# A change to a kernel

A Trainium2 kernel in raw Bass. Each change is traced through the code before it is run; then its result is given, and at the end why.

## The inputs

From the reference program:

~~~python
kernel_name = 'mk_gnn_ffn_d1_gnn_r8_6ff0ff'
~~~

The reference program's inputs, by name, type and shape:

~~~text
x: float32 [6250, 512]
src: int32 [100000]
dst: int32 [100000]
edge_attr_8: float32 [100000, 8]
L0_gnn_W: float32 [512, 512]
L0_gnn_b: float32 [512]
L0_gnn_w_att_src: float32 [8, 64]
L0_gnn_w_att_dst: float32 [8, 64]
L0_ffn_Wa: float32 [3, 160, 160]
L0_ffn_ba: float32 [3, 160]
L0_ffn_Ws: float32 [3, 160, 160]
L0_ffn_bs: float32 [3, 160]
~~~

## The kernel

This version passes the check below. Parts that the changes do not touch are left out, as marked.

~~~python
import math
from contextlib import ExitStack
import concourse.bass as bass
import numpy as np
from concourse import mybir
F32 = mybir.dt.float32
I32 = mybir.dt.int32
BF16 = mybir.dt.bfloat16
ALU = mybir.AluOpType
ACT = mybir.ActivationFunctionType
AX = mybir.AxisListType.X
P = 128
N, D, HEADS, E = 6250, 512, 8, 100000
# ... lines 14 to 17 left out
NODES = NODE_TILES * P
ROWS = NODES + P
NOWHERE = NODES
DC = D // P
HALF = D // 2 + HEADS // 2
ROW = 2 * HALF
GROUP = 7
GROUP_EDGES = P * GROUP
GROUPS = -(-E // GROUP_EDGES)
EDGE_TILES = GROUPS * GROUP
SLOTS = 6
EARLY_GROUPS = 2
# ... lines 30 to 42 stand in the diff
SAFE_WIDTH = 64.0
GE = 160
REM = GE - P
# ... lines 46 to 48 left out
OPS_AT = 16
PAIRS = OPS_AT + 18
COMBOS = [(0, 0), (0, 1), (1, 0), (1, 1)]
OUTS = 6
CHUNK = 4
CHUNKS = NODE_TILES // CHUNK
# ... lines 55 to 86 left out
def wait_alone(eng, semaphore, value, went_on):
    eng.wait_ge(semaphore, value)
    eng.sem_inc(went_on, 1)
# ... lines 90 to 93 left out
def split3(vector, wait, d, whole, hi, mid, lo, rest):
    vector.tensor_copy(hi, whole).then_inc(d["hi"], 1)
    wait(d["hi"], 1)
    vector.tensor_tensor(rest, whole, hi, ALU.subtract).then_inc(d["rest"], 1)
# ... lines 98 to 102 left out
    vector.tensor_copy(lo, rest).then_inc(d["lo"], 1)
def gather_group(pool, t, keep, g, freed=None):
    for j in range(GROUP):
        if freed is not None:
            freed(j)
        pool.indirect_dma_start(
            out=keep["gathered"][:, g % SLOTS, j, :], out_offset=None, in_=t["h"][:, :],
            in_offset=bass.IndirectOffsetOnAxis(ap=keep["src"][:, g, j:j + 1], axis=0)
        ).then_inc(keep["s_g"][g % SLOTS], 16)
def project(nc, top, banks, t, keep):
    with ExitStack() as ctx:
        def sb(name, shape, dt=F32):
            return ctx.enter_context(nc.sbuf_tensor(name, shape, dt))
        def sem(name):
            return top.enter_context(nc.semaphore(name))
# ... lines 118 to 130 left out
        zeros = sb("zeros", [P, ROW])
# ... lines 132 to 146 left out
        spread = sb("spread", [P, SPREAD])
        early = sb("early", [P, 2 * HEADS])
        late = sb("late", [P, 2 * HEADS])
# ... lines 150 to 155 left out
        rel = keep["rel"][:, :].rearrange("p (g j) -> p g j", j=GROUP)
        bases = keep["bases"]
        s_wt = sem("wt_loaded")
        s_bias, s_both, s_ident = sem("bias_loaded"), sem("w_both_loaded"), sem("ident_loaded")
        s_edges, s_dist, s_nodes = sem("edge_arrays_loaded"), sem("dist_loaded"), sem("node_no_loaded")
        s_w1, s_mlp = sem("w1_loaded"), sem("mlp_weights_loaded")
        s_part, s_zero, s_eps = sem("part_set"), sem("zeros_set"), sem("eps_set")
        s_ztab = sem("zeros_stored")
        s_x = [sem(f"x_loaded{i}") for i in range(X)]
        s_xT = [sem(f"xT_loaded{i}") for i in range(X)]
        s_out = [sem(f"hrow_stored{i}") for i in range(R)]
        s_ptab = [sem(f"parts_stored{i}") for i in range(2)]
        names = "mean wc centre squares std rstd h pre leak row prod esrc edst kept split chain turn reach w1".split()
        d = {k: sem("pro_" + k) for k in names}
# ... lines 170 to 172 left out
        with nc.Block() as block:
            @block.sync
            def _(sp):
# ... lines 176 to 196 left out
                sp.dma_start(w_both[:, :, :], t["w_both"]).then_inc(s_both, 16)
                load(2)
                sp.dma_start(keep["ident"][:, :], t["ident"]).then_inc(s_ident, 16)
# ... lines 200 to 205 stand in the diff
                    if u >= 3:
                        store(u - 3)
                    if u >= 5 and (u - 5) % BATCH == BATCH - 1:
                        store_parts((u - 5) // BATCH)
                    if u == 2:
                        for name in ("src", "dst"):
# ... lines 212 to 220 stand in the diff
                    if u == 6 + DIST_PIECES:
                        sp.dma_start(w1_raw[:, :, :], t["w1"]).then_inc(s_w1, 16)
                        sp.dma_start(w1_pick[:, :], t["w1_pick"]).then_inc(s_w1, 16)
# ... lines 224 to 226 left out
                        for name in ("b2", "b3", "countdown", "fold"):
                            sp.dma_start(keep[name][:, :], t[name]).then_inc(s_mlp, 16)
                        sp.dma_start(keep["digits"][:, :, :], t["digits"]).then_inc(s_mlp, 16)
# ... lines 230 to 237 stand in the diff
            def _(pool):
                nc.gpsimd.memset(part[:, :], 1.0 / D).then_inc(s_part, 1)
                nc.gpsimd.memset(eps[:, :], EPS).then_inc(s_eps, 1)
                nc.gpsimd.memset(zeros[:, :], 0.0).then_inc(s_zero, 1)
# ... lines 242 to 245 left out
                for n in range(NODE_TILES):
# ... lines 247 to 249 left out
                    pool.wait_ge(d["row"], n + 1)
                    for w in range(2):
# ... lines 252 to 258 stand in the diff
                    gather_group(pool, t, keep, g)
            @block.vector
            def _(dve):
# ... lines 262 to 264 left out
                def scale(n):
# ... lines 266 to 270 left out
                    nc.vector.scalar_tensor_tensor(
                        row_halves(hrow[:, n % R, :]), ps_h[n % B].rearrange("p (a d) -> p a d", a=2), rstd[:, n % X, :],
                        bias[:, :].rearrange("p (a d) -> p a d", a=2), ALU.mult, ALU.add).then_inc(d["pre"], 1)
# ... lines 274 to 278 left out
                def heads(n):
# ... lines 280 to 283 left out
                    nc.vector.tensor_reduce(keep["edst"][:, n * HEADS:(n + 1) * HEADS],
                                            prod[:, n % 2, 1, :].rearrange("p (h d) -> p h d", h=HEADS), AX,
                                            ALU.add).then_inc(d["edst"], 1)
                def split(b):
                    whole = keep["edst"][:, b * BATCH * HEADS:(b + 1) * BATCH * HEADS].rearrange("p (n h) -> p n h", h=HEADS)
                    hi, mid, lo = (parts3[:, b % 2, :, i, :] for i in range(3))
# ... lines 290 to 293 left out
                    nc.vector.tensor_copy(hi, whole).then_inc(d["split"], 1)
                    dve.wait_ge(d["split"], 5 * b + 1)
                    nc.vector.tensor_tensor(left, whole, hi, ALU.subtract).then_inc(d["split"], 1)
# ... lines 297 to 301 left out
                    nc.vector.tensor_copy(lo, left).then_inc(d["split"], 1)
                chained = 0
                def chain(ins):
                    nonlocal chained
                    chained += 1
                    ins.then_inc(d["chain"], 1)
                def after_chain():
                    dve.wait_ge(d["chain"], chained)
                def edges(step):
                    at = 2 * HEADS
# ... lines 312 to 314 left out
                        chain(nc.vector.tensor_copy(rel, keep["dst"][:, :, :]))
# ... lines 316 to 322 left out
                    elif step == 2:
                        after_chain()
                        chain(nc.vector.tensor_reduce(over[:, :], rel, AX, ALU.max))
                    elif step == 3:
                        chain(nc.vector.tensor_reduce(least[:, :], rel, AX, ALU.min))
                    elif step == 4:
                        after_chain()
                        chain(nc.vector.tensor_reduce(spread[:, at:at + 1], over[:, :], AX, ALU.max))
                        chain(nc.vector.tensor_reduce(spread[:, at + 1:at + 2], least[:, :], AX, ALU.min))
                        chain(nc.vector.tensor_reduce(spread[:, at + 2:at + 3], steps[:, :], AX, ALU.max))
                        chain(nc.vector.tensor_copy(spread[:, at + 3:at + 4], bases[:, 0:1]))
                        after_chain()
                        chain(nc.vector.tensor_tensor(over[:, 0:GROUPS - 1], over[:, 0:GROUPS - 1], steps[:, :],
                                                      ALU.subtract))
# ... lines 337 to 349 stand in the diff
                for c in range(DC):
                    dve.wait_ge(d["mean"], 1)
# ... lines 352 to 466 left out
def attend_any(nc, top, banks, t, keep, branch_semaphores):
    with ExitStack() as ctx:
        def sb(name, shape, dt=F32):
            return ctx.enter_context(nc.sbuf_tensor(name, shape, dt))
        def sem(name):
            branch_semaphores.append(top.enter_context(nc.semaphore(name)))
            return branch_semaphores[-1]
        before = sb("before", [P, P])
# ... lines 475 to 496 left out
        msg = sb("msg", [P, D])
        put_f = sb("put_f", [P, 1])
        zeros = sb("any_zeros", [P, ROW])
        maxima = sb("maxima", [P, NODE_TILES + 1, 2 * HEADS])
        src = keep["src"][:, :, :].rearrange("p g j -> p (g j)")
        dst = keep["dst"][:, :, :].rearrange("p g j -> p (g j)")
# ... lines 503 to 505 left out
        sums, weights = banks[3], banks[4]
        s_load, s_tables, s_blank, s_maxima = sem("edges_loaded"), sem("tables_set"), sem("zeros_blank"), sem("maxima_set")
        s_src, s_dst, s_dc, s_put = sem("src_idx_set"), sem("dst_idx_set"), sem("dcol_set"), sem("put_idx_set")
        s_pool_on = sem("pool_went_on")
# ... lines 510 to 512 left out
        done = {k: sem("any_" + k) for k in names}
        chain = "same earlier n_earlier put_f score e tile_max coef".split()
        s_chain = sem("any_chain")
        s_scaled = sem("any_scaled")
        with nc.Block() as block:
# ... lines 518 to 526 left out
            def _(pool):
                def gather(out, table, idx, semaphore):
                    pool.indirect_dma_start(out=out[:, :], out_offset=None, in_=table[:, :],
                                            in_offset=bass.IndirectOffsetOnAxis(ap=idx[:, :], axis=0)
                                            ).then_inc(semaphore, 16)
                def scatter(table, row, semaphore):
                    pool.indirect_dma_start(out=table[:, :],
                                            out_offset=bass.IndirectOffsetOnAxis(ap=put_idx[:, :], axis=0),
                                            in_=row[:, :], in_offset=None, bounds_check=ROWS - 1,
                                            oob_is_err=False).then_inc(semaphore, 16)
# ... lines 537 to 552 left out
            def _(dve):
# ... lines 554 to 561 left out
                for n in edge_turns(dve):
# ... lines 563 to 595 left out
                    for b in range(2):
                        last = nc.vector.tensor_tensor(
# ... lines 598 to 600 left out
                        if b == 0:
                            last.then_inc(done["masked"], 1)
                    last.then_inc(done["masked"], 1)
# ... lines 604 to 618 left out
                    nc.vector.tensor_tensor(wide(msg[:, :]), row_values(grow[:, :]), over_values(coef[:, :]), ALU.mult
                                            ).then_inc(done["msg"], 1)
                    dve.wait_ge(s_a, 16 * (n + 1))
                    nc.vector.tensor_tensor(row_values(arow[:, :]), row_values(arow[:, :]),
                                            over_values(exps[:, 0:HEADS]), ALU.mult).then_inc(s_scaled, 1)
                    nc.vector.tensor_tensor(row_heads(arow[:, :]), row_heads(arow[:, :]), by_half(exps[:, 0:HEADS]),
                                            ALU.mult).then_inc(s_scaled, 1)
                    dve.wait_ge(s_scaled, 2 * (n + 1))
                    dve.wait_ge(done["sums"], n + 1)
                    nc.vector.tensor_tensor(row_values(anew[:, :]), row_values(arow[:, :]), wide(sums[:, :]), ALU.add
                                            ).then_inc(done["anew"], 1)
                    nc.vector.tensor_tensor(row_heads(anew[:, :]), row_heads(arow[:, :]),
                                            by_half(weights[:, 0:HEADS]), ALU.add).then_inc(done["anew"], 1)
# ... lines 632 to 637 left out
            def _(pe):
                for n in edge_turns(pe):
# ... lines 640 to 643 left out
                    for h in range(HEADS):
                        k = h % (HEADS // 2)
                        last = nc.tensor.transpose(e_t[h // (HEADS // 2)][:, k * P:(k + 1) * P], e_wide[:, h, :],
                                                   keep["ident"][:, :])
                    last.then_inc(done["eT"], 1)
                    pe.wait_ge(done["msg"], n + 1)
                    nc.tensor.matmul(sums[:, :], same[:, :], msg[:, :], start=True, stop=True)
                    nc.tensor.matmul(weights[:, 0:HEADS], same[:, :], exps[:, HEADS:2 * HEADS], start=True,
                                     stop=True).then_inc(done["sums"], 1)
def attend_windows(nc, top, psum, t, keep, branch_semaphores):
    with ExitStack() as ctx:
        def sb(name, shape, dt=F32):
            return ctx.enter_context(nc.sbuf_tensor(name, shape, dt))
# ... lines 657 to 669 stand in the diff
        shift = sb("w_shift", [P, T, GROUP, HEADS])
# ... lines 671 to 682 stand in the diff
        wsum, stats, mean_var, std = keep["wsum"], keep["stats"], keep["mean_var"], keep["std"]
# ... lines 684 to 697 stand in the diff
            return member[:, g % M, j, :].bitcast(BF16).rearrange("p (c w) -> p c w", w=2)[:, :, 1]
        def rounds(lead, drain):
            for u in range(-lead, GROUPS + drain):
                yield u
        def stage(g, do):
            if 0 <= g < GROUPS:
                do(g)
        with nc.Block() as block:
            @block.sync
            def _(sp):
                def base_of(g):
                    return sp.value_load(keep["bases_int"][0:1, g:g + 1], min_val=0, max_val=NODES)
                def load_window(g):
                    base = base_of(g)
                    if g >= M:
                        sp.wait_ge(d["edge_dst"], g - M + 1)
                    sp.dma_start(window[:, g % M, :], t["shifts"][bass.ds(base, P), :]).then_inc(s_win[g % M], 16)
# ... lines 715 to 723 stand in the diff
                    for c in range(AHEAD):
                        rows = slice(c * CHUNK * P, (c + 1) * CHUNK * P)
# ... lines 726 to 753 stand in the diff
                    nc.vector.tensor_reduce(
                        at_dst[:, g % T, :, :], edge_dst(g).rearrange("p (j q c) -> p j c q", j=GROUP, q=3), AX, ALU.add
                    ).then_inc(d["at_dst"], 1)
                    dve.wait_ge(d["at_dst"], g + 1)
                    nc.vector.tensor_tensor(raised[:, :, :], at_dst[:, g % T, :, :], keep["reach"][:, 0:HEADS]
                                            .unsqueeze(1).to_broadcast([P, GROUP, HEADS]), ALU.add
                                            ).then_inc(d["raised"], 1)
                    dve.wait_ge(d["raised"], g + 1)
                    nc.vector.scalar_tensor_tensor(shift[:, g % T, :, :], raised[:, :, :], SLOPE, raised[:, :, :],
                                                   ALU.mult, ALU.max).then_inc(d["shift"], 1)
                def scores(g):
# ... lines 765 to 774 left out
                    if g >= T:
                        dve.wait_ge(d["ex"], g - T + 1)
                    nc.vector.tensor_tensor(diff[:, g % T, :, :], leaky[:, :, :], shift[:, g % T, :, :],
                                            ALU.subtract).then_inc(d["diff"], 1)
                def messages(g):
# ... lines 780 to 786 left out
                    for j in range(GROUP):
                        values = row_values(gathered[:, s, j, :])
                        nc.vector.tensor_tensor(
                            values, values, by_half(coef[:, j * HEADS:(j + 1) * HEADS]).unsqueeze(3)
                            .to_broadcast([P, 2, HEADS // 2, HD]), ALU.mult).then_inc(d["msg"], 1)
                def add_row(c, j):
# ... lines 793 to 802 left out
                    nc.vector.tensor_tensor(values, values, by_half(rsum[:, j, :]).unsqueeze(3)
                                            .to_broadcast([P, 2, HEADS // 2, HD]), ALU.mult).then_inc(fin["scaled"], 1)
                    dve.wait_ge(fin["scaled"], n + 1)
                    row = x[:, c, j, :].rearrange("p (a w) -> p a w", a=2)
                    nc.vector.tensor_tensor(row, row, row_halves(agg[:, j, :]), ALU.add).then_inc(fin["x1"], 1)
                    dve.wait_ge(fin["x1"], n + 1)
                    nc.vector.bn_stats(stats[:, j, :], x[:, c, j, :]).then_inc(fin["stats"], 1)
                def measure(c):
                    dve.wait_ge(fin["stats"], (c + 1) * CHUNK)
                    for j in range(CHUNK):
                        nc.vector.bn_aggr(mean_var[:, c, j, :], stats[:, j, :]).then_inc(fin["mean_var"], 1)
                def affine(c):
# ... lines 815 to 817 left out
                    nc.vector.scalar_tensor_tensor(offset[:, c, :], mean_var[:, c, :, 0], -1.0, rstd[:, c, :],
                                                   ALU.mult, ALU.mult).then_inc(fin["affine"], 1)
                    nc.vector.tensor_scalar_add(more[:, c, :], rstd[:, c, :], 1.0).then_inc(fin["affine"], 1)
                def front(u):
                    for c in range(AHEAD):
                        step = u - FRONT_ROUND - FRONT_STEP * c
# ... lines 824 to 826 left out
                            measure(c)
                        if step == 7:
# ... lines 829 to 844 stand in the diff
                    pe.wait_ge(d["member"], g + 1)
# ... lines 846 to 852 stand in the diff
                    pe.wait_ge(s_win[g % M], 16 * (g // M + 1))
                    if g >= 2:
# ... lines 855 to 861 stand in the diff
                        last = nc.tensor.matmul(sums_of(g)[:, a, :], member[:, g % M, j, :],
                                                gathered[:, g % S, j, a * HALF:(a + 1) * HALF], start=start, stop=stop)
                    return last
                def add_up(g):
# ... lines 866 to 889 stand in the diff
                    return nc.scalar.activation(out, in_, ACT.Copy)
                def exps(g):
                    act.wait_ge(d["diff"], g + 1)
                    nc.scalar.activation(rows_heads(gathered[:, g % S, :, :]), tiles_by_half(diff[:, g % T, :, :]),
                                         ACT.Exp).then_inc(d["ex"], 1)
                def turn_member(g):
# ... lines 896 to 907 stand in the diff
                        step = u - FRONT_ROUND - FRONT_STEP * c
                        if step == 5:
                            act.wait_ge(fin["mean_var"], (c + 1) * CHUNK)
                            nc.scalar.activation(std[:, c, :], mean_var[:, c, :, 1], ACT.Sqrt, bias=keep["eps"][:, 0:1]
                                                 ).then_inc(fin["std"], 1)
                        if step == 8:
                            act.wait_ge(fin["affine"], 2 * (c + 1))
                            for j in range(CHUNK):
# ... lines 916 to 918 left out
                copy(ident16[:, :], keep["ident"][:, :]).then_inc(s_i16, 1)
                for u in rounds(5, 2):
# ... lines 921 to 927 left out
def make_features(nc, dve, keep, spare, c, k):
    y, feats, flags, countdown, d = (keep[n] for n in ("y", "feats", "flags", "countdown", "d"))
    hits, best, first, ops_rest = (spare[n] for n in ("hits", "best", "first", "ops_rest"))
# ... lines 931 to 936 left out
    def spread(in_):
        return in_.unsqueeze(2).to_broadcast([P, k, 3, 2])
    codes = y[:, s, 0:k, X_OP_ADD:X_OP_SUB + 1]
    nc.vector.tensor_copy(ops(0), spread(codes)).then_inc(d["ops"], 1)
    for j in range(k):
        nc.vector.scalar_tensor_tensor(hits[:, j, :], y[:, s, j, 16:80], 0.5, countdown[:, :],
                                       ALU.is_gt, ALU.mult).then_inc(d["hits"], 1)
# ... lines 944 to 951 left out
    nc.vector.tensor_copy(ops(1), spread(ops_rest[:, 0:k, :])).then_inc(d["ops"], 1)
# ... lines 953 to 962 left out
    nc.vector.tensor_copy(ops(2), spread(ops_rest[:, 0:k, :])).then_inc(d["ops"], 1)
# ... lines 964 to 972 left out
def finish(nc, banks, t, keep, done):
    with ExitStack() as ctx:
        def sb(name, shape, dt=F32):
            return ctx.enter_context(nc.sbuf_tensor(f"{name}_after_{done}", shape, dt))
        C, X, A, R, F = CHUNK, X_SLOTS, AGG_SLOTS, OUT_SLOTS, 3
# ... lines 978 to 989 left out
        agg = [keep["agg_ahead"], from_ring(C, ROW)]
# ... lines 991 to 1000 left out
        ident16 = sb("fident16", [P, P], BF16)
# ... lines 1002 to 1023 left out
        s_i16, s_x, s_agg, s_out, d = (keep[n] for n in ("s_i16", "s_x", "s_agg", "s_out", "d"))
# ... lines 1025 to 1032 left out
        def rounds(lead, drain):
            return range(-lead, ALL + drain)
        def stage(c, do):
            if 0 <= c < ALL:
                do(c, size(c))
# ... lines 1038 to 1040 left out
        with nc.Block() as block:
            @block.sync
            def _(sp):
# ... lines 1044 to 1046 left out
                    rows = slice(c * C * P, (c * C + k) * P)
                    sp.dma_start(x(c)[:, 0:k, :], t["x"][rows, :].rearrange("(k p) n -> p k n", p=P)
                                 ).then_inc(s_x[c % X], 16)
# ... lines 1050 to 1055 stand in the diff
                def store(c, k):
                    sp.wait_ge(d["placed"], tiles(c + 1))
                    sp.wait_ge(d["tail"], TAIL_STEPS * (c + 1))
# ... lines 1059 to 1064 left out
                for c in rounds(4, 2):
                    front(c + 4, load_agg)
                    front(c + 4, load_x)
                    stage(c - 1, store)
# ... lines 1069 to 1071 left out
            def _(pool):
                def add_x(c, k):
                    pool.wait_ge(s_x[c % X], 16 * (c // X + 1))
                    for j in range(k):
                        pool.wait_ge(d["scaled"], tiles(c) + j + 1)
                        row = x(c)[:, j, :].rearrange("p (a w) -> p a w", a=2)
                        nc.gpsimd.tensor_tensor(row, row, row_halves(agg[c % A][:, j, :]), ALU.add).then_inc(d["x1"], 1)
                def choose(c, k):
# ... lines 1080 to 1083 left out
                    mark, add, sub = (flags[:, c % 2, 0:k, i] for i in range(3))
                    done = CHOOSE_STEPS * c
                    nc.gpsimd.tensor_tensor(picks[:, c % F, 0:k, 0], mark, add, ALU.mult).then_inc(d["choose"], 1)
                    nc.gpsimd.tensor_tensor(both[:, 0:k, 0], mark, sub, ALU.mult).then_inc(d["choose"], 1)
                    pool.wait_ge(d["choose"], done + 2)
                    nc.gpsimd.tensor_tensor(both[:, 0:k, 1], both[:, 0:k, 0], add, ALU.mult).then_inc(d["choose"], 1)
# ... lines 1090 to 1093 left out
                    nc.gpsimd.tensor_tensor(active[:, c % F, 0:k], picks[:, c % F, 0:k, 0], picks[:, c % F, 0:k, 1],
                                            ALU.add).then_inc(d["choose"], 1)
                    pool.wait_ge(d["choose"], done + 5)
                    nc.gpsimd.tensor_tensor(active2[:, c % F, 0:k], active[:, c % F, 0:k], active[:, c % F, 0:k],
                                            ALU.add).then_inc(d["choose"], 1)
# ... lines 1099 to 1160 left out
            def _(pe):
                def transpose(c, k):
                    pe.wait_ge(d["ops"], 5 * (c + 1))
                    pe.wait_ge(d["nibbles"], tiles(c + 1))
                    if c >= 1:
                        pe.wait_ge(d["featsT"], c)
                    for j in range(k):
                        last = nc.tensor.transpose(feats_t[0:PAIRS, j * P:(j + 1) * P], feats[:, c % 2, j, :],
                                                   ident16[:, :])
                    last.then_inc(d["feats_t"], 1)
# ... lines 1171 to 1184 left out
                def layer2_tiles(c, k):
                    w = k * P
                    for g in range(4):
                        part = slice(REM * g, REM * (g + 1))
                        last = nc.tensor.matmul(layer[g][:, 0:w], w2[part, 4 + g, :], h1[part, 4, 0:w], start=False,
                                                stop=True)
                    last.then_inc(d["mm2"], 1)
                    for g in range(4):
                        part = slice(REM * g, REM * (g + 1))
                        last = nc.tensor.matmul(layer[4][part, 0:w], w2[:, 8 + g, part], h1[:, g, 0:w], start=False,
# ... lines 1195 to 1206 left out
                def layer3_fold(c, k):
                    pe.wait_ge(d["outsT"], c + 1)
                    for j in range(k):
                        last = nc.tensor.matmul(y3[:, 8 * j:8 * j + 8], outsT[:, j * P:(j + 1) * P], fold[:, :],
# ... lines 1211 to 1319 left out
def program(nc, t):
    with ExitStack() as top:
        def sb(name, shape, dt=F32):
            return top.enter_context(nc.sbuf_tensor("k_" + name, shape, dt))
        keep = {
            "src": sb("src", [P, GROUPS, GROUP], I32),
            "dst": sb("dst", [P, GROUPS, GROUP], I32),
            "dist": sb("dist", [P, EDGE_TILES, HEADS]),
            "rel": sb("rel", [P, EDGE_TILES]),
            "bases": sb("bases", [P, GROUPS]),
# ... lines 1330 to 1339 left out
            "x_ahead": sb("x_ahead", [P, AHEAD, CHUNK, D]),
            "agg_ahead": sb("agg_ahead", [P, CHUNK, ROW]),
            "y": sb("y", [P, 2, CHUNK, HEAD]),
            "wsum": sb("wsum", [P, CHUNK, HEADS]),
            "stats": sb("fstats", [P, CHUNK, 6]),
            "mean_var": sb("fmean_var", [P, 2, CHUNK, 2]),
            "std": sb("fstd", [P, 2, CHUNK]),
            "rstd": sb("frstd", [P, 2, CHUNK]),
            "more": sb("more", [P, 2, CHUNK]),
            "offset": sb("offset", [P, 2, CHUNK]),
            "feats": sb("feats", [P, 2, CHUNK, PAIRS], BF16),
# ... lines 1351 to 1357 stand in the diff
        }
        psum = top.enter_context(nc.psum_tensor("bank", [P, 8, 512], F32))
        banks = [psum[:, i, :] for i in range(8)]
        t["h"] = nc.dram_tensor("table_h", (ROWS, ROW), F32).ap()
        t["agg"] = nc.dram_tensor("table_agg", (ROWS, ROW), F32).ap()
        t["maxima"] = nc.dram_tensor("table_maxima", (ROWS, 2 * HEADS), F32).ap()
        t["shifts"] = nc.dram_tensor("table_shifts", (ROWS, 3 * HEADS), BF16).ap()
# ... lines 1365 to 1371 stand in the diff
        names = ("wsum rsum scaled x1 stats mean_var std rstd affine y res ops nibbles best hits flags choose "
                 "feats_t featsT mm1 h1 mm2 h2 wide outsT y3 tail hot placed").split()
        keep["d"] = {k: sem("fin_" + k) for k in names}
        branch_semaphores = []
        keep["gathered"] = top.enter_context(nc.sbuf_tensor("gathered", [P, SLOTS, GROUP, ROW], F32))
# ... lines 1377 to 1381 left out
        with nc.Else():
            attend_windows(nc, top, psum, t, keep, branch_semaphores)
            finish(nc, banks, t, keep, AHEAD)
def layout(x, src, dst, edge_attr_8, L0_gnn_W, L0_gnn_b, L0_gnn_w_att_src, L0_gnn_w_att_dst,
# ... lines 1386 to 1414 left out
    for g, (net, pos) in enumerate(COMBOS):
        w, b = nets[net]
        last = slice(REM * g, REM * (g + 1))
        for part in range(3):
            rows = [(4 * part + pos, w[0][:, NIB_A]), (4 * part + 2 + pos, w[0][:, NIB_B]), (12 + part, b[0])]
            for i in range(3):
                at = OPS_AT + 6 * i + 2 * part
# ... lines 1422 to 1455 left out
~~~

## The check

Each version is built for the chip and then run in the instruction-level simulator with its race detector on. The run must end, and the outputs must be finite and agree with the reference within bounds. A version can fail by a data race, a semaphore race, a deadlock, NaN or inf, wrong values, a read of memory that it has not written, or a refusal by the build. The simulator fills memory that was never written with NaN and refuses most reads of bytes that still belong to an earlier tile. The race detector takes semaphore waits and drains, with what follows from them, as order. Queue order serves between TensorE's matmuls and transposes, except in the row-tile case below; on another engine it does not order a compute instruction's write after an earlier compute instruction's read, whatever the distance. It also counts as data races, when nothing orders them, two engines on one PSUM bank and 32-partition quadrant, reads included; two matmuls from different row tiles of one tiling mode into one bank and quadrant; and two Pool instructions in which different Q7 cores both read or both write the same 16 partitions, the cores being counted from each operand's start partition. A wait on an engine's compute instruction covers its earlier compute instructions. Most reads of SBUF or PSUM bytes last written under another tensor's name are refused, padding included.

## Change 1, to the kernel above

~~~diff
--- before.py
+++ after.py
@@ -30,13 +30,19 @@
 EARLY_TILES = 40
 BATCH = 7
 DIST_PIECES = 8
-MEASURES = 6
+MEASURES = 7
 AHEAD = 2
-READY = 60
-FRONT_ROUND = 68
+READY = 63
+FRONT_ROUND = 77
+REACH = 120
+COLS = REACH + 1
+SHARED = ((0, 64), (64, 96), (96, GROUPS))
+SHARED_ROUND = (68, 100)
+SHARED_BACK = (75, 107)
+LATE_CHUNK = 8
 FRONT_STEP = 12
 SPREAD = 2 * HEADS + MEASURES
-SPREAD_DONE = 20
+SPREAD_DONE = 21
 TINY = 1e-30
 FAR = 1 << 20
 LOWEST = -3e38
@@ -200,6 +206,7 @@
                 sp.wait_ge(s_zero, 1)
                 sp.dma_start(t["h"][NODES:ROWS, :], zeros[:, :]).then_inc(s_ztab, 16)
                 sp.dma_start(t["shifts"][NODES:ROWS, :], zeros[:, 0:3 * HEADS // 2].bitcast(BF16)).then_inc(s_ztab, 16)
+                sp.dma_start(t["agg"][0:1, :], zeros[0:1, :]).then_inc(s_ztab, 16)
                 for u in range(NODE_TILES + 3):
                     if u + 3 < NODE_TILES:
                         load(u + 3)
@@ -212,9 +219,13 @@
                             sp.dma_start(keep[name][:, :, :], t[name]).then_inc(s_edges, 16)
                         sp.dma_start(bases[:, :].bitcast(I32), t["first_dst"]).then_inc(s_edges, 16)
                         sp.dma_start(keep["node_no"][:, :], t["node_no"]).then_inc(s_nodes, 16)
-                        with nc.allow_non_contiguous_dma(reason="one column of node numbers"):
-                            sp.dma_start(keep["node_col"][:, :], t["node_no"][0:1, :].rearrange("o p -> p o")
+                        with nc.allow_non_contiguous_dma(reason="a column of first nodes"):
+                            sp.dma_start(keep["base_col"][:, :], t["dst"][0:1, :, 0:1].rearrange("o g j -> g (o j)")
                                          ).then_inc(s_nodes, 16)
+                            for i, (lo, hi) in enumerate(SHARED):
+                                sp.dma_start(keep["base_of"][0:hi - lo, i:i + 1],
+                                             t["dst"][0:1, lo:hi, 0:1].rearrange("o g j -> g (o j)")
+                                             ).then_inc(s_nodes, 16)
                     if 6 <= u < 6 + DIST_PIECES:
                         some = slice((u - 6) * EDGE_TILES // DIST_PIECES, (u - 5) * EDGE_TILES // DIST_PIECES)
                         sp.dma_start(keep["dist"][:, some, :], t["dist"][:, some, :]).then_inc(s_dist, 16)
@@ -230,8 +241,8 @@
                 store_parts(NODE_TILES // BATCH - 1)
                 sp.wait_ge(s_dist, 16 * DIST_PIECES)
                 sp.wait_ge(s_mlp, 16 * 7)
-                sp.wait_ge(s_nodes, 32)
-                sp.wait_ge(s_ztab, 32)
+                sp.wait_ge(s_nodes, 16 * (2 + len(SHARED)))
+                sp.wait_ge(s_ztab, 48)
                 for b in range(NODE_TILES // BATCH - 2, NODE_TILES // BATCH):
                     sp.wait_ge(s_ptab[b % 2], filled(b, 2))
             @block.gpsimd
@@ -252,7 +263,7 @@
                         nc.gpsimd.tensor_tensor(wide(prod[:, n % 2, w, :]), row_values(hrow[:, n % R, :]),
                                                 wide(w_both[:, w, :]), ALU.mult).then_inc(d["prod"], 1)
                 pool.wait_ge(s_edges, 48)
-                pool.wait_ge(s_ztab, 32)
+                pool.wait_ge(s_ztab, 48)
                 for n in range(NODE_TILES - R, NODE_TILES):
                     pool.wait_ge(s_out[n % R], filled(n, R))
                 for g in range(EARLY_GROUPS):
@@ -337,13 +348,16 @@
                     elif step == 5:
                         after_chain()
                         chain(nc.vector.tensor_reduce(spread[:, at + 4:at + 5], over[:, 0:GROUPS - 1], AX, ALU.max))
-                        chain(nc.vector.tensor_scalar(spread[:, at:at + 1], spread[:, at:at + 1], -float(P - 1), None,
+                        chain(nc.vector.tensor_scalar(spread[:, at:at + 1], spread[:, at:at + 1], -float(REACH), None,
                                                       ALU.add))
                         chain(nc.vector.tensor_scalar(spread[:, at + 5:at + 6], bases[:, READY + 1:READY + 2], -1.0,
                                                       float(AHEAD * CHUNK * P), ALU.mult, ALU.add))
+                        late = SHARED[2][0]
+                        chain(nc.vector.tensor_scalar(spread[:, at + 6:at + 7], bases[:, late:late + 1], -1.0,
+                                                      float(LATE_CHUNK * CHUNK * P), ALU.mult, ALU.add))
                         chain(nc.vector.tensor_scalar(spread[:, at + 1:at + 2], spread[:, at + 1:at + 2], -1.0, None,
                                                       ALU.mult))
-                        chain(nc.vector.tensor_scalar(spread[:, at + 2:at + 3], spread[:, at + 2:at + 3], -float(P),
+                        chain(nc.vector.tensor_scalar(spread[:, at + 2:at + 3], spread[:, at + 2:at + 3], -float(REACH),
                                                       None, ALU.add))
                 def highest_of(first, last):
                     return esrc[:, first:last, :, :].rearrange("p n s h -> p (s h) n")
@@ -657,13 +671,13 @@
         def sem(name):
             return branch_semaphores.pop() if branch_semaphores else top.enter_context(nc.semaphore(name))
         S = SLOTS
-        M = 8
+        M = 7
         T = 4
         Q = 3
         PARTS = 3 * HEADS
         gathered, s_g = keep["gathered"], keep["s_g"]
-        member = sb("member", [P, M, GROUP, P])
-        memberT = sb("memberT", [P, T, GROUP, P], BF16)
+        member = sb("member", [P, M, GROUP, COLS])
+        memberT = sb("memberT", [COLS, T, GROUP, P], BF16)
         window = sb("window", [P, M, PARTS], BF16)
         at_dst = sb("at_dst", [P, T, GROUP, HEADS])
         raised = sb("w_raised", [P, GROUP, HEADS])
@@ -671,12 +685,16 @@
         score = sb("w_score", [P, GROUP, HEADS])
         leaky = sb("w_leaky", [P, GROUP, HEADS])
         diff = sb("w_diff", [P, T, GROUP, HEADS])
-        summed = sb("summed", [P, Q, ROW])
-        carried = sb("carried", [P, GROUPS - 1])
+        summed = sb("summed", [COLS, Q, ROW])
+        most = SHARED[0][1]
+        shared = sb("shared", [GROUPS, ROW])
+        shared_before = sb("shared_before", [GROUPS, ROW])
+        base_col = sb("base_col_f", [GROUPS, 1])
+        same_base = sb("same_base", [GROUPS, most])
         ident16 = sb("w_ident16", [P, P], BF16)
         member_t = psum[:, 4, :].bitcast(BF16)
         coef = psum[:, 6, 0:GROUP * HEADS]
-        node_no = psum[:, 6, GROUP * HEADS:GROUP * HEADS + P]
+        node_no = psum[:, 6, GROUP * HEADS:GROUP * HEADS + COLS]
         rsum = sb("rsum_ahead", [P, CHUNK, HEADS])
         spare = feature_spare(sb)
         x, agg, y = keep["x_ahead"], keep["agg_ahead"], keep["y"]
@@ -684,14 +702,22 @@
         rstd, more, offset = keep["rstd"], keep["more"], keep["offset"]
         fin = keep["d"]
         s_no_kept = sem("node_no_kept")
-        s_carried, s_i16 = sem("carried_set"), sem("w_ident16_set")
+        s_same, s_i16 = sem("same_base_set"), sem("w_ident16_set")
+        s_merged, s_whole, s_before = sem("shared_merged"), sem("shared_whole"), sem("shared_before_read")
+        s_back = keep["s_back"]
         s_pool_on = sem("w_pool_went_on")
         s_put = [sem(f"w_stored{i}") for i in range(Q)]
         s_win = [sem(f"w_window_loaded{i}") for i in range(M)]
         names = ("member member_t memberT edge_dst at_dst raised shift score leaky diff ex coef msg sums evac").split()
         d = {k: sem("w_" + k) for k in names}
         def sums_of(g):
-            return psum[:, 2 * (g % 2):2 * (g % 2) + 2, 0:HALF]
+            return psum[0:COLS, 2 * (g % 2):2 * (g % 2) + 2, 0:HALF]
+        def merged(i):
+            at = SHARED_ROUND[i] if i < 2 else GROUPS
+            lo, hi = SHARED[i]
+            return psum[lo:hi, 2 * (at % 2):2 * (at % 2) + 2, 0:HALF]
+        def stored(g):
+            return 32 * (g // Q + 1)
         def edge_dst(g):
             return psum[:, 5 if g % 2 else 7, 0:GROUP * PARTS]
         def member16(g, j):
@@ -715,9 +741,12 @@
                 def store(g):
                     base = base_of(g)
                     if g >= 1:
-                        sp.wait_ge(s_put[(g - 1) % Q], 16 * ((g - 1) // Q + 1))
+                        sp.wait_ge(s_put[(g - 1) % Q], stored(g - 1))
+                    sp.dma_start(shared_before[g:g + 1, :], t["agg"][bass.ds(base, 1), :]).then_inc(s_before, 16)
                     sp.wait_ge(d["evac"], g + 1)
-                    sp.dma_start(t["agg"][bass.ds(base, P), :], summed[:, g % Q, :]).then_inc(s_put[g % Q], 16)
+                    sp.dma_start(t["agg"][1:, :][bass.ds(base, REACH), :], summed[1:COLS, g % Q, :]
+                                 ).then_inc(s_put[g % Q], 16)
+                    sp.dma_start(shared[g:g + 1, :], summed[0:1, g % Q, :]).then_inc(s_put[g % Q], 16)
                 for u in rounds(6, 2):
                     stage(u + 6, load_window)
                     stage(u - 2, store)
@@ -726,28 +755,39 @@
                         if u == 20 + c:
                             sp.dma_start(x[:, c, :, :], t["x"][rows, :].rearrange("(k p) n -> p k n", p=P)
                                          ).then_inc(keep["s_x"][c], 16)
-                        if u == READY + 3 + FRONT_STEP * c:
+                        if u == FRONT_ROUND - 4 + FRONT_STEP * c:
                             if c == 0:
-                                sp.wait_ge(s_put[READY % Q], 16 * (READY // Q + 1))
+                                sp.wait_ge(s_back, 16)
                             else:
                                 sp.wait_ge(fin["x1"], CHUNK * c)
                             sp.dma_start(agg[:, :, :], t["agg"][rows, :].rearrange("(k p) n -> p k n", p=P)
                                          ).then_inc(keep["s_agg"][c], 16)
                 for g in range(GROUPS - Q, GROUPS):
-                    sp.wait_ge(s_put[g % Q], 16 * (g // Q + 1))
+                    sp.wait_ge(s_put[g % Q], stored(g))
             @block.gpsimd
             def _(pool):
+                def put_shared(i):
+                    lo, hi = SHARED[i]
+                    wait_alone(pool, s_whole, i + 1, s_pool_on)
+                    pool.indirect_dma_start(
+                        out=t["agg"][:, :], out_offset=bass.IndirectOffsetOnAxis(ap=keep["base_of"][0:hi - lo, i:i + 1], axis=0),
+                        in_=shared[lo:hi, :], in_offset=None, bounds_check=ROWS - 1, oob_is_err=False
+                    ).then_inc(s_back, 16)
                 for g in range(EARLY_GROUPS, GROUPS):
                     gather_group(pool, t, keep, g, None if g < S else (
                         lambda j: wait_alone(pool, d["sums"], (g - S) * GROUP + j + 1, s_pool_on)))
+                    for i in range(2):
+                        if g == SHARED_BACK[i]:
+                            put_shared(i)
+                put_shared(2)
             @block.vector
             def _(dve):
                 def make_member(g):
                     if g >= M:
                         dve.wait_ge(d["sums"], GROUP * (g - M + 1))
                     nc.vector.tensor_tensor(
-                        member[:, g % M, :, :], node_no.unsqueeze(1).to_broadcast([P, GROUP, P]),
-                        keep["rel"][:, g * GROUP:(g + 1) * GROUP].unsqueeze(2).to_broadcast([P, GROUP, P]),
+                        member[:, g % M, :, :], node_no.unsqueeze(1).to_broadcast([P, GROUP, COLS]),
+                        keep["rel"][:, g * GROUP:(g + 1) * GROUP].unsqueeze(2).to_broadcast([P, GROUP, COLS]),
                         ALU.is_equal).then_inc(d["member"], 1)
                 def look_up(g):
                     dve.wait_ge(d["edge_dst"], g + 1)
@@ -829,16 +869,33 @@
                             affine(c)
                         if step == 10:
                             make_features(nc, dve, keep, spare, c, CHUNK)
-                nc.vector.tensor_copy(node_no, keep["node_no"][:, :]).then_inc(s_no_kept, 1)
-                nc.vector.scalar_tensor_tensor(carried[:, :], keep["bases"][:, 0:GROUPS - 1], keep["node_col"][:, 0:1],
-                                               keep["bases"][:, 1:], ALU.add, ALU.is_equal).then_inc(s_carried, 1)
+                def whole_shared(i):
+                    lo, hi = SHARED[i]
+                    dve.wait_ge(s_merged, i + 1)
+                    dve.wait_ge(s_before, 16 * hi)
+                    nc.vector.tensor_tensor(shared[lo:hi, :].rearrange("p (a w) -> p a w", a=2), merged(i),
+                                            shared_before[lo:hi, :].rearrange("p (a w) -> p a w", a=2), ALU.add
+                                            ).then_inc(s_whole, 1)
+                def same_bases():
+                    nc.vector.tensor_copy(base_col[:, :], keep["base_col"][:, :]).then_inc(s_same, 1)
+                    dve.wait_ge(s_same, 1)
+                    for lo, hi in SHARED:
+                        nc.vector.tensor_scalar(same_base[lo:hi, 0:hi - lo], keep["bases"][lo:hi, lo:hi],
+                                                base_col[lo:hi, 0:1], None, ALU.is_equal).then_inc(s_same, 1)
+                nc.vector.tensor_copy(node_no, keep["node_no"][:, 0:COLS]).then_inc(s_no_kept, 1)
                 dve.wait_ge(s_no_kept, 1)
                 for u in rounds(5, 0):
                     stage(u, scores)
                     stage(u + 1, look_up)
                     stage(u + 5, make_member)
                     stage(u, messages)
+                    if u == READY:
+                        same_bases()
+                    for i in range(2):
+                        if u == SHARED_ROUND[i]:
+                            whole_shared(i)
                     front(u)
+                whole_shared(2)
             @block.tensor
             def _(pe):
                 def transpose(g):
@@ -846,7 +903,7 @@
                     if g >= 1:
                         pe.wait_ge(d["memberT"], g)
                     for j in range(GROUP):
-                        last = nc.tensor.transpose(member_t[:, j * P:(j + 1) * P], member16(g, j), ident16[:, :])
+                        last = nc.tensor.transpose(member_t[0:COLS, j * P:(j + 1) * P], member16(g, j), ident16[:, :])
                     last.then_inc(d["member_t"], 1)
                 def at_edges(g):
                     pe.wait_ge(d["memberT"], g + 1)
@@ -855,7 +912,7 @@
                         pe.wait_ge(d["at_dst"], g - 1)
                     for j in range(GROUP):
                         last = nc.tensor.matmul(edge_dst(g)[:, j * PARTS:(j + 1) * PARTS], memberT[:, g % T, j, :],
-                                                window[:, g % M, :], start=True, stop=True)
+                                                window[0:COLS, g % M, :], start=True, stop=True)
                     last.then_inc(d["edge_dst"], 1)
                 def add_tile(g, j, start, stop):
                     for a in range(2):
@@ -866,24 +923,28 @@
                     pe.wait_ge(d["member"], g + 1)
                     if g >= 2:
                         pe.wait_ge(d["evac"], g - 1)
-                    for j in range(GROUP - 1):
+                    for i in range(2):
+                        if g == SHARED_ROUND[i]:
+                            merge(i)
+                            pe.wait_ge(s_whole, i + 1)
+                    for j in range(GROUP):
                         pe.wait_ge(d["msg"], g * GROUP + j + 1)
-                        add_tile(g, j, j == 0, False).then_inc(d["sums"], 1)
-                def add_carried(g):
-                    if g >= 1:
-                        pe.wait_ge(d["evac"], g)
-                        for a in range(2):
-                            nc.tensor.matmul(sums_of(g)[0:1, a, :], carried[:, g - 1:g],
-                                             summed[:, (g - 1) % Q, a * HALF:(a + 1) * HALF], start=False, stop=False)
-                    pe.wait_ge(d["msg"], (g + 1) * GROUP)
-                    add_tile(g, GROUP - 1, False, True).then_inc(d["sums"], 1)
+                        add_tile(g, j, j == 0, j == GROUP - 1).then_inc(d["sums"], 1)
+                def merge(i):
+                    lo, hi = SHARED[i]
+                    pe.wait_ge(s_same, 1 + len(SHARED))
+                    pe.wait_ge(s_put[(hi - 1) % Q], stored(hi - 1))
+                    for a in range(2):
+                        last = nc.tensor.matmul(merged(i)[:, a, :], same_base[lo:hi, 0:hi - lo],
+                                                shared[lo:hi, a * HALF:(a + 1) * HALF], start=True, stop=True)
+                    last.then_inc(s_merged, 1)
                 pe.wait_ge(s_i16, 1)
-                pe.wait_ge(s_carried, 1)
-                for u in rounds(5, 1):
+                for u in rounds(5, 0):
                     stage(u + 3, at_edges)
                     stage(u + 5, transpose)
-                    stage(u - 1, add_carried)
                     stage(u, add_up)
+                pe.wait_ge(d["evac"], GROUPS)
+                merge(2)
             @block.scalar
             def _(act):
                 def copy(out, in_):
@@ -896,12 +957,12 @@
                     act.wait_ge(d["member_t"], g + 1)
                     if g >= T:
                         act.wait_ge(d["edge_dst"], g - T + 1)
-                    copy(memberT[:, g % T, :, :], member_t[:, 0:GROUP * P].rearrange("p (j c) -> p j c", j=GROUP)
+                    copy(memberT[:, g % T, :, :], member_t[0:COLS, 0:GROUP * P].rearrange("p (j c) -> p j c", j=GROUP)
                          ).then_inc(d["memberT"], 1)
                 def evacuate(g):
                     act.wait_ge(d["sums"], GROUP * (g + 1))
                     if g >= Q:
-                        act.wait_ge(s_put[g % Q], 16 * (g // Q))
+                        act.wait_ge(s_put[g % Q], stored(g - Q))
                     copy(summed[:, g % Q, :].rearrange("p (a w) -> p a w", a=2), sums_of(g)).then_inc(d["evac"], 1)
                 def front(u):
                     for c in range(AHEAD):
@@ -1050,6 +1111,8 @@
                 def load_agg(c, k):
                     if c >= A:
                         sp.wait_ge(d["x1"], tiles(c - A + 1))
+                    if done and c >= LATE_CHUNK:
+                        sp.wait_ge(keep["s_back"], 16 * len(SHARED))
                     rows = slice(c * C * P, (c * C + k) * P)
                     sp.dma_start(agg[c % A][:, 0:k, :], t["agg"][rows, :].rearrange("(k p) n -> p k n", p=P)
                                  ).then_inc(s_agg[c % A], 16)
@@ -1351,7 +1414,8 @@
             "flags": sb("flags", [P, 2, CHUNK, 3]),
             "reach": sb("reach", [P, 2 * HEADS]),
             "node_no": sb("node_no", [P, P]),
-            "node_col": sb("node_col", [P, 1]),
+            "base_col": sb("base_col", [GROUPS, 1], I32),
+            "base_of": sb("base_of", [SHARED[0][1], len(SHARED)], I32),
             "general": sb("general", [P, 1], I32),
             "ident": top.enter_context(nc.sbuf_tensor("ident", [P, P], F32)),
             "edst": top.enter_context(nc.sbuf_tensor("edst", [P, NODE_TILES * HEADS], F32)),
@@ -1365,7 +1429,7 @@
         keep["s_g"] = [top.enter_context(nc.semaphore(f"gathered{i}")) for i in range(SLOTS)]
         def sem(name):
             return top.enter_context(nc.semaphore(name))
-        keep["s_i16"] = sem("fin_ident16_set")
+        keep["s_i16"], keep["s_back"] = sem("fin_ident16_set"), sem("shared_put_back")
         keep["s_x"] = [sem(f"chunk_x_loaded{i}") for i in range(X_SLOTS)]
         keep["s_agg"] = [sem(f"chunk_agg_loaded{i}") for i in range(AGG_SLOTS)]
         keep["s_out"] = [sem(f"out_stored{i}") for i in range(OUT_SLOTS)]
~~~

### Trace

1. Hunks in order.
 - Constants: MEASURES 7, READY 63, FRONT_ROUND 77, REACH 120, COLS 121, SHARED splits at 64 and 96, LATE_CHUNK 8, SPREAD_DONE 21.
 - project/sync: a zero row goes into `agg[0:1]` (s_ztab to 48), and `base_col` and `base_of` are loaded (s_nodes to 80).
 - project/vector: REACH replaces P-1 and P, and one new measure is added.
 - attend_windows: `member` has M=7 and 121 columns, `memberT` and `summed` have 121 partitions, and `shared`, `shared_before`, `base_col`, `same_base`, s_merged, s_whole, s_before and s_back are new.
 - sync: `store` reads one old row, writes rows 1..120 and puts row 0 in `shared`. The first early load of `agg` waits on s_back.
 - gpsimd: `put_shared` scatters.
 - vector: `whole_shared`, `same_bases`.
 - tensor: `merge` is added and `add_carried` removed.
 - scalar: 121-partition copies, waits by `stored`.
 - finish: `load_agg` waits for s_back 48 when `c >= LATE_CHUNK`.

2. Shapes. GROUPS = ceil(100000/896) = 112, so SHARED is (0,64), (64,96), (96,112). `same_base[lo:hi]` starts at partitions 0, 64 and 96, and the matmul outputs `merged(i)` start at the same partitions, in banks 0 and 1 (68, 100 and 112 are even). K and M are 64, 32 and 16, which are legal tile positions. `node_no` ends at column 56+121 = 177 of bank 6. HALF = 260 fits one bank. Operands close.

3. Is each new buffer written before its read? `base_col` and `base_of` arrive before the sync engine's `wait_ge(s_nodes, 80)`: one node_no, one base_col and three base_of loads make 5 x 16. `agg` row 0 is zeroed before store(0) reads it, under s_ztab 48. `shared[g]` is written by store(g). `same_base` is written at u=63 with s_same reaching 4, and `merge` waits for 4. These close.

4. Does row coverage hold? Store(g) writes rows base+1..base+120. The measure on steps bounds the next base by 120, so row base(g+1) has the previous group's part when `shared_before[g+1]` reads it after `s_put` of g. For g=111 the base is below 6250, so base+120 stays under ROWS = 6400. Equal bases inside one segment sum through `same_base`, and duplicate scatter rows carry equal data. The arithmetic closes.

5. PSUM order for merge(0). At g=68 PE waits `d["evac"] >= 67`, so evacuate(66) has left banks 0 and 1. It then waits s_put[0] >= stored(63) = 32*22 = 704. Stores 0, 3, ..., 63 give 22 x 32 = 704, and store(66) is issued only after stores 63, 64 and 65 are waited for, so nothing else can fill that count. After the merge, `pe.wait_ge(s_whole, 1)` holds add_up(68) until the Vector read ends. merge(2) waits for evac 112. No bank conflict is found.

6. Can it deadlock? Sync at u=73 waits s_back 16. Pool gives it after gather(75), whose release needs sums(69). Sums(69) needs add_up(68), which needs s_whole 1, from Vector at u=68, which needs s_merged 1 and s_before 1024; the stores up to 63 were issued by u=65. Windows are loaded six ahead. put_shared(1) at 107 needs Vector's u=100, and gather(107) needs sums(101), after merge(1). There is no cycle.

7. Is the s_back 16 wait clean? put_shared(1) needs s_whole 2, which needs merge(1), which waits for store(95). Sync issues that after its u=73 wait. So a second scatter's increments cannot reach the first wait. Closed.

8. Is the s_before wait clean? Vector runs `dve.wait_ge(s_before, 16 * hi)`, 1024 for i=0. Each store(g) issues `shared_before[g:g+1]` with `.then_inc(s_before, 16)`, and no line of sync waits on s_before. Store(64), at u=66, waits only `s_put[0] >= 704`, which belongs to the other two DMAs of store(63). Then it issues its own read, also incrementing s_before. Stores 65 to 67 can follow, since only add_up(68) is held by s_whole.
 The value 1024 can therefore be made with increments from reads 64 to 67 while read 63 lacks some. The Trainium skill's DMA page warns of exactly this: two DMAs in flight on one semaphore let a later one's early completions fill an earlier one's count. It also says completion is not FIFO per issuing engine.
 Does s_put of store(63) cover read 63 anyway? It counts different DMAs on the same queue, and the skill gives the completion semaphore as the ordering that a kernel author has. The check orders by waits, and none here waits for read 63's own increment before read 64 is issued. The same holds at i=1, with 1536. At i=2 the count 1792 is the full total, so that one is clean.

9. Is put_shared(1) waited for before its rows are read? Its rows run from base(64) to base(95). In finish, chunk 7 covers rows 3584..4095, and load_agg(7) skips the s_back wait because 7 < 8. In the printed lines s_back is waited for only at 16 and 48. Later gathers on the Pool queue have their own waits, on semaphores other than the scatter's. Whether a Block's end drains DMAs is not printed. This is a second, later suspicion: a possible DRAM race.

10. Remaining places. `evacuate` waits stored(g-3) before rewriting `summed`, and that covers both puts. `member` with M=7 is rewritten after sums of g-7, and its transpose came earlier on PE. `whole_shared` writes `shared[lo:hi]` after s_merged, while sync writes higher partitions. These close.

11. Weighing. Values, shapes and cycles hold. The s_before wait at round 68 is met first, on every schedule where store(64) is already issued, and no line orders that increment against the wait. The unwaited scatter comes later. If the checker counts DMAs of one queue as completing in order, both would vanish; the care with per-slot semaphores elsewhere argues against that. The forecast is a semaphore race on s_before.

Verdict before the run: it fails with a semaphore race (chance of passing: 35 in 100).

### Result

The version failed with a semaphore race.

~~~text
SemaphoreRace: DVE (I-15274) waits for semaphore $217 any_exps >= 1024, which can be met by SP (I-5580) (incremented it to 16), SP (I-5617) (incremented it to 32), SP (I-5654) (incremented it to 48), SP (I-5691) (incremented it to 64), SP (I-5728) (incremented it to 80), SP (I-5765) (incremented it to 96), SP (I-5802) (incremented it to 112), SP (I-5839) (incremented it to 128), SP (I-5876) (incremented it to 144), SP (I-5913) (incremented it to 160), SP (I-5950) (incremented it to 176), SP (I-5987) (incremented it to 192), SP (I-6024) (incremented it to 208), SP (I-6061) (incremented it to 224), SP (I-6098) (incremented it to 240), SP (I-6135) (incremented it to 256), SP (I-6172) (incremented it to 272), SP (I-6209) (incremented it to 288), SP (I-6246) (incremented it to 304), SP (I-6284) (incremented it to 320), SP (I-6322) (incremented it to 336), SP (I-6359) (incremented it to 352), 
~~~

## Trying a fix

Step 8 found it: 1024 is `16 * hi` at i=0, and $217, printed as any_exps, is `s_before`, its semaphore reused. The list, cut at 352, shows SP's reads. Each read must wait for its predecessors; step 9's scatter needs the same order and a wait for 32.

~~~diff
--- before.py
+++ after.py
@@ -743,4 +743,5 @@
                     if g >= 1:
                         sp.wait_ge(s_put[(g - 1) % Q], stored(g - 1))
+                        sp.wait_ge(s_before, 16 * g)
                     sp.dma_start(shared_before[g:g + 1, :], t["agg"][bass.ds(base, 1), :]).then_inc(s_before, 16)
                     sp.wait_ge(d["evac"], g + 1)
@@ -765,8 +766,11 @@
                 for g in range(GROUPS - Q, GROUPS):
                     sp.wait_ge(s_put[g % Q], stored(g))
+                sp.wait_ge(s_back, 16 * 2)
             @block.gpsimd
             def _(pool):
                 def put_shared(i):
                     lo, hi = SHARED[i]
+                    if i >= 1:
+                        wait_alone(pool, s_back, 16 * i, s_pool_on)
                     wait_alone(pool, s_whole, i + 1, s_pool_on)
                     pool.indirect_dma_start(
~~~

Read 64 now follows a wait for 1024, so its increments come after those that Vector counts; 1536 closes likewise. Pool's waits for 16 and 32 order the scatters, so sync can wait for 32 before chunk 7 is loaded. No new cycle appears, since scatter 1 needs nothing after store(95). The remaining risk is a fault hidden until now, such as the detector's view of dynamic DRAM rows in `agg`. Chance of passing: 75 in 100.

The patched version passed the check.

The pass confirms that waiting for `16 * g` before read g removes the reported race; it was not run on a chip. The fault is cured with more order than needed: "Each read must wait" is too strong, since reads 64 and 96 alone needed it. The try's "scatter 1 needs nothing after store(95)" is false: scatter 1 follows gather(107), whose sums(101) need evacuate(99) and through it store(96). No cycle arises even so, because sync's wait for 32 stands after its last store. The `s_back` hunks guess at what a Block's end waits for; no run tested them alone.

## Why change 1 failed

A wait for a count is safe from an increment that it did not count if that increment is ordered after the wait, or after the increments that the wait counted. The check's result rests on this, and the Trainium skill's DMA page gives the matching advice of one semaphore per in-flight slot. Before the change a store made a single DMA, on its slot's `s_put`, and the next store waited for it.

On a chip the danger is unclear: the page shows stale data from shared counts, but its strongly ordered increments may let the later `s_put` increments cover read 63.

The trace in hindsight. Step 8 decided it, with the right wait and the right cause. Step 4's "The arithmetic closes" goes too far: it treats equal bases inside one segment only. No printed line excludes equal bases at groups 63 and 64, or 95 and 96, where the later scatter would overwrite the row with a sum that lacks the earlier segment's part; the pass on the drawn inputs does not settle that case. Step 11's doubt, whether the checker counts one queue's DMAs as completing in order, is settled: it does not. Step 9's doubt about chunk 7 and the second scatter stays open: it rests on what a Block's end waits for, and the patched version, which waits for that scatter, cannot show whether the wait was needed.

To carry over. When a change adds a DMA per loop trip that counts into one semaphore, and a wait takes a partial count of it, check that this count is waited for before a later trip issues; here a wait on the neighbouring DMAs' semaphore did not order it for the checker.
